# A change to a kernel

A Trainium2 kernel in Tile. Each change is traced through the code before it is run; then its result is given, and at the end why.

## The inputs

The reference program's inputs, by name, type and shape:

~~~text
x: float32 [1250, 768]
src: int32 [20000]
dst: int32 [20000]
L0_gnn_norm_g: float32 [768]
L0_gnn_norm_b: float32 [768]
L0_gnn_W1: float32 [768, 768]
L0_gnn_a_src1: float32 [4, 192]
L0_gnn_a_dst1: float32 [4, 192]
L0_gnn_b1: float32 [768]
L0_gnn_W2: float32 [768, 192]
L0_gnn_a_src2: float32 [2, 96]
L0_gnn_a_dst2: float32 [2, 96]
L0_gnn_b2: float32 [192]
L0_gnn_Wu: float32 [960, 768]
L0_gnn_bu: float32 [768]
L0_mix_w_qkv: float32 [768, 2304]
L0_mix_w_proj: float32 [768, 768]
L0_mix_b_proj: float32 [768]
L0_ffn_router_w: float32 [768, 8]
L0_ffn_w_gate: float32 [8, 768, 768]
L0_ffn_w_up: float32 [8, 768, 768]
L0_ffn_w_down: float32 [8, 768, 768]
L0_ffn_ws_gate: float32 [768, 384]
L0_ffn_ws_up: float32 [768, 384]
L0_ffn_ws_down: float32 [384, 768]
L0_ffn_sg_w: float32 [768, 1]
L0_ffn_sg_b: float32 [1]
~~~

## The kernel

This version passes the check below. Parts that the changes do not touch are left out, as marked.

~~~python
from contextlib import ExitStack
import concourse.bass as bass
import concourse.tile as tile
from concourse import mybir
from concourse.masks import make_identity
from concourse._compat import with_exitstack
F32 = mybir.dt.float32
F16 = mybir.dt.float16
BF16 = mybir.dt.bfloat16
I8 = mybir.dt.int8
I16 = mybir.dt.int16
I32 = mybir.dt.int32
AF = mybir.ActivationFunctionType
ALU = mybir.AluOpType
AX = mybir.AxisListType
PSUM = bass.MemoryType.PSUM
P = 128
TP = 125
NT = 10
N = TP * NT
D = 768
KD = D // P
HALF = D // 2
CHUNKS = [(0, 375), (375, 375), (750, 500)]
EPS = 1e-5
SLOPE = 0.2
H1, C1 = 4, 192
H2, C2 = 2, 96
NH, HD = 12, 64
NPAIR = NH // 2
NE, HID, HS = 8, 768, 384
ECH = 160
CB, CW = 50, 50
HT = NT
PART = 64
NPART = P // PART
NBLK = -(-((NE - 2) * NPART - 2 * (-N // PART)) // NPART)
NSURE = -(-(2 * N + NE * PART // 2) // P)
NSLOT = NBLK * P
CO = H2 * (C2 + 1) + 2 * H2
CG = CO + 2
TINY = 2.0 ** -64
def part_bcast(ap, parts, n):
    return bass.AP(tensor=ap.tensor, offset=ap.offset, ap=[[0, parts], [1, n]])
@with_exitstack
def gps_block(ctx: ExitStack, tc: tile.TileContext, x, src, dst, norm_g, norm_b, W1, a_src1, a_dst1, b1,
# ... lines 47 to 49 left out
    const = ctx.enter_context(tc.tile_pool(name="const", bufs=1, reuse_waits="tile"))
    big = ctx.enter_context(tc.tile_pool(name="big", bufs=1, reuse_waits="tile"))
    dram = ctx.enter_context(tc.tile_pool(name="slots", bufs=1, space=bass.MemoryType.DRAM))
    xd = dram.tile([N, D], F32, name="xd")
    who = dram.tile([NSLOT, 1], I32, name="who")
    ys = dram.tile([NSLOT, D], F32, name="ys")
    xd_t = xd.rearrange("(t p) d -> t p d", p=TP)
    who_b = who.rearrange("(b p) o -> b (p o)", p=P)
    who_p = who.rearrange("(b p) o -> p (b o)", p=P)
    ys_b = ys.rearrange("(b p) d -> b p d", p=P)
    acc = big.tile([TP, NT, D], F32, name="acc")
    x_t = x.rearrange("(t p) d -> p t d", p=TP)
    ident = const.tile([P, P], F32, name="ident")
    make_identity(nc, ident)
    pair_mask = const.tile([P, P], F32, name="pair_mask")
# ... lines 65 to 67 left out
    sgb = const.tile([TP, 1], F32, name="sgb")
    b1w2 = const.tile([TP, CO], F32, name="b1w2")
    ctx_g = ExitStack()
    h1pool = ExitStack()
    h1p = h1pool.enter_context(tc.tile_pool(name="h1p", bufs=1, side="right", reuse_waits="tile"))
    G = h1p.tile([TP, NT, H1, CG], F32, name="G")
    s1 = h1p.tile([TP, NT, 2, H1], F32, name="s1")
    edpool = ExitStack()
    edp = edpool.enter_context(tc.tile_pool(name="edges", bufs=1, side="right", reuse_waits="tile"))
    wg = edp.tile([P, KD, H1 * CG], F32, name="wg")
    steps16 = edp.tile([TP, 2 * CB * HT], F16, name="steps16")
    nc.gpsimd.iota(steps16, pattern=[[1, 2 * CB * HT]], base=0, channel_multiplier=0,
                   allow_small_or_imprecise_dtypes=True)
    ident16 = edp.tile([TP, TP], F16, name="ident16")
    nc.gpsimd.tensor_copy(ident16, ident[:TP, :TP])
    lo = edp.tile([TP, ECH], F32, name="lo")
    lo16 = edp.tile([TP, ECH], F16, name="lo16")
    key = edp.tile([TP, ECH], F32, name="key")
    rel = edp.tile([TP, ECH], F32, name="rel")
    bw = edp.tile([TP, 2, 2 * CG], F32, name="bw")
    bias = edp.tile([TP, 2, HALF], F32, name="bias")
    turned_ = ExitStack()
    xnp = turned_.enter_context(tc.tile_pool(name="xnp", bufs=1, reuse_waits="tile"))
    xnT = xnp.tile([P, KD, N], F32, name="xnT")
    def rsqrt(pool, ve, n, name):
        s = pool.tile([TP, 3, n], F32, name=f"{name}_rs", tag=f"rs{n}")
        r, q, y = (s[:, i, :] for i in range(3))
        nc.scalar.activation(r, ve, AF.Sqrt)
        nc.vector.reciprocal(y, r)
        nc.vector.tensor_mul(q, y, y)
        nc.vector.tensor_mul(q, q, ve)
        nc.vector.tensor_scalar(q, q, -0.5, 1.5, op0=ALU.mult, op1=ALU.add)
        nc.vector.tensor_mul(r, q, y)
        return r
    def moments(pool, srcs, name):
        n = len(srcs)
        mv = pool.tile([TP, n, 2], F32, name=f"{name}_mv", tag=f"mv{n}")
        for i, a in enumerate(srcs):
            st = pool.tile([TP, 2, 6], F32, name=f"{name}_st", tag="ln_st", bufs=4)
            for s in range(2):
                nc.vector.bn_stats(st[:, s, :], a[:, s * HALF:(s + 1) * HALF])
            nc.vector.bn_aggr(mv[:, i, :], st)
        ve = pool.tile([TP, n], F32, name=f"{name}_ve", tag=f"ve{n}")
        nc.vector.tensor_scalar(ve, mv[:, :, 1], EPS, None, op0=ALU.add)
        return mv, rsqrt(pool, ve, n, name)
    tokp = ExitStack()
    p1w_ = tokp.enter_context(tc.tile_pool(name="tokw", bufs=2, side="right", reuse_waits="tile"))
    def norm(t0):
        mv, r = moments(p1w_, [acc[:, t, :] for t in range(t0, t0 + 2)], f"ln1_{t0}")
        ve2 = p1w_.tile([TP, 2], F32, name="ve2")
        nc.vector.tensor_mul(ve2, r, r)
        nc.vector.tensor_mul(ve2, ve2, mv[:, :, 1])
        nc.vector.tensor_scalar(ve2, ve2, EPS, None, op0=ALU.add)
        return mv, r, rsqrt(p1w_, ve2, 2, f"ln2_{t0}")
    with tc.tile_pool(name="ph1", bufs=1, reuse_waits="tile") as p1, tc.tile_pool(name="ph1w", bufs=2, reuse_waits="tile") as p1w, \
            tc.tile_pool(name="ph1ps", bufs=2, space=PSUM, reuse_waits="tile") as ps:
        w2 = p1.tile([C2, 2 * H1, H2 * C2], F32, name="w2")
        nc.sync.dma_start(w2, W2.rearrange("(k p) f -> p k f", p=C2))
        w1_t = W1.rearrange("(k p) f -> p k f", p=P)
        wub = p1.tile([C2, H2, D], F32, name="wub0")
        w1s, w1d = [], []
        for k0 in range(0, KD, 2):
            w1 = p1w.tile([P, 2, D], F32, name="w1", bufs=3)
# ... lines 131 to 133 left out
        for t in range(NT):
            get = nc.gpsimd.dma_start(acc[:, t, :], x_t[:, t, :])
            if t == 0:
                tc.add_manual_dep(get.ins, w1d[1].ins.name, mybir.DependencyInfo(
                    mybir.DependencyClass.Sync, mybir.DependencyReason.DATA), reason="queue order")
        nc.sync.dma_start(wub, Wu[D:D + H2 * C2, :].rearrange("(k p) f -> p k f", p=C2))
        ends_i = p1.tile([ECH // 2, 2, 2 * TP], I32, name="ends_i")
        nc.sync.dma_start(ends_i[:, 0, :], src.rearrange("(r e) -> r e", e=2 * TP))
        nc.sync.dma_start(ends_i[:, 1, :], dst.rearrange("(r e) -> r e", e=2 * TP))
        ra = p1.tile([KD, P], F32, name="ra")
        rb = p1.tile([3 * 2 * H1 + H2, C2], F32, name="rb")
# ... lines 145 to 148 left out
        a2 = p1.tile([C2, 2, H2 * C2], F32, name="a2")
        nc.scalar.dma_start(a2[:, 0, :], part_bcast(a_src2, C2, H2 * C2))
        nc.scalar.dma_start(a2[:, 1, :], part_bcast(a_dst2, C2, H2 * C2))
        nbb = p1.tile([C2, D], F32, name="nbb")
        nc.scalar.dma_start(nbb, part_bcast(norm_b, C2, D))
        br = p1.tile([2, D], F32, name="br")
# ... lines 155 to 157 left out
        def turned(rows, n, w, name):
            pt = ps.tile([P, 4, P], F32, name=f"p_{name}", tag="tr")
            nc.tensor.transpose(pt[:w, 0, :n], rows, ident[:n, :n])
            c = p1.tile([w, n], F32, name=name)
            nc.scalar.copy(c, pt[:w, 0, :n])
            return c
        bc = turned(rb, 3 * 2 * H1 + H2, C2, "bc")
        gb = turned(ra, KD, P, "gb")
        w2x = p1.tile([C2, 2 * H1, CG], F32, name="w2x")
# ... lines 167 to 169 left out
        for j in range(2):
            o = H2 * (C2 + 1) + j * H2
            for k0 in range(0, 2 * H1, 4):
                pr = p1w.tile([C2, 4, H2, C2], F32, name="pr")
# ... lines 174 to 178 left out
        bw1 = p1.tile([C2, KD, 2 * H1], F32, name="bw1")
        for k in range(KD):
            wt = p1w.tile([C2, 2 * H1, P], F32, name="wt")
            for j0 in range(0, 2 * H1, 4):
                pt = ps.tile([P, 4, P], F32, name="p_w1", tag="tr")
# ... lines 184 to 186 left out
            wb1 = p1w.tile([C2, 2 * H1, P], F32, name="wb1", bufs=1)
            nc.vector.tensor_mul(wb1, wt, nbb[:, None, k * P:(k + 1) * P].to_broadcast([C2, 2 * H1, P]))
            nc.vector.tensor_reduce(bw1[:, k, :], wb1, axis=AX.X, op=ALU.add)
            pm = ps.tile([P, 2, 512], F32, name="p_wg", tag="mm", bufs=3)
# ... lines 191 to 197 left out
        bws = p1.tile([C2, 2 * H1], F32, name="bws")
        nc.vector.tensor_reduce(bws, bw1.rearrange("p k j -> p j k"), axis=AX.X, op=ALU.add)
        pb = ps.tile([TP, 2, 512], F32, name="pb", tag="mm", bufs=3)
# ... lines 201 to 206 left out
        ones = p1.tile([P, TP], F32, name="ones")
        nc.gpsimd.memset(ones, 1.0)
        pb2 = ps.tile([TP, 2, 512], F32, name="pb2", tag="mm", bufs=3)
# ... lines 210 to 216 left out
        pb3 = ps.tile([TP, 2, 512], F32, name="pb3", tag="mm", bufs=3)
# ... lines 218 to 224 left out
        src_f = p1.tile([TP, ECH], F32, name="src_f")
        dst_f = p1.tile([TP, ECH], F32, name="dst_f")
        ends_f = p1.tile([ECH // 2, 2, 2 * TP], F32, name="ends_f")
        nc.gpsimd.tensor_copy(ends_f, ends_i)
        for i, cols in enumerate((src_f, dst_f)):
            pe = ps.tile([P, 4, P], F32, name="pe", tag="tr")
# ... lines 231 to 234 left out
        hi = p1.tile([TP, ECH], F32, name="hi")
        nc.vector.tensor_scalar(hi, src_f, float(TP), None, op0=ALU.is_ge)
# ... lines 237 to 241 left out
        base = p1.tile([TP, ECH], F32, name="base")
        nc.gpsimd.iota(base, pattern=[[TP * HT, ECH // 16], [8 * HT, 16]], base=-22 * HT, channel_multiplier=0,
                       allow_small_or_imprecise_dtypes=True)
        nc.vector.tensor_sub(rel, key, base)
    def weights(dst_tile, w):
        nc.sync.dma_start(dst_tile, w.rearrange("(k p) f -> p k f", p=P))
    early = turned_.enter_context(tc.tile_pool(name="early", bufs=1, reuse_waits="tile"))
    gp = ctx_g.enter_context(tc.tile_pool(name="graph", bufs=1, reuse_waits="tile"))
    cntT = gp.tile([TP, NT, N], I16, name="cntT")
    absent = gp.tile([TP, NT, N], I8, name="absent")
    kv_t = w_qkv.rearrange("(k p) (j f) -> p k j f", p=P, j=3)
    wkv0 = early.tile([P, KD, 2, 2 * P], F32, name="wkv0", tag="early")
    for j in range(2):
        nc.sync.dma_start(wkv0[:, :, j, :], kv_t[:, :, j + 1, 0:2 * P])
    with tc.tile_pool(name="cnt", bufs=1, reuse_waits="tile") as cp, \
            tc.tile_pool(name="tokps", bufs=2, space=PSUM, reuse_waits="tile") as ps, \
            tc.tile_pool(name="cntps", bufs=3, space=PSUM, reuse_waits="tile") as pcp:
        zero = cp.tile([P, D], F32, name="zero")
        nc.gpsimd.memset(zero, 0.0)
        nc.sync.dma_start(who_b, zero[:NBLK, :P].bitcast(I32))
        for j in range(NSURE, NBLK):
            nc.sync.dma_start(ys_b[j], zero)
        off = cp.tile([TP, ECH], F32, name="off")
        nc.vector.tensor_scalar(off, rel, 0.0, None, op0=ALU.is_lt)
        nc.vector.scalar_tensor_tensor(off, rel, float(CW * HT), off, op0=ALU.is_ge, op1=ALU.add)
        offs = cp.tile([TP, 2], F32, name="offs")
        nc.vector.tensor_reduce(offs[:, 0:1], off, axis=AX.X, op=ALU.add)
        nc.vector.memset(offs[:, 1:2], 1.0)
        po = ps.tile([P, 4, P], F32, name="po", tag="tr")
        nc.tensor.matmul(po[0:1, 0, 0:1], offs[:, 0:1], offs[:, 1:2], start=True, stop=True)
        off_i = cp.tile([1, 1], I32, name="off_i")
        nc.vector.tensor_copy(off_i, po[0:1, 0, 0:1])
        NB = N // CB
        BC = CB * HT
        firsts = [c // 16 * TP + c % 16 * 8 - 22 for c in range(ECH)]
        reach = [range(max(f, 0) // CB, (min(f + CW, N) - 1) // CB + 1) for f in firsts]
        wide = [cp.tile([TP, 2 * BC], F16, name=f"wide{i}") for i in range(6)]
        for w in wide:
            nc.gpsimd.memset(w[:, BC:], 0.0)
        def counted(b, pc):
            nc.scalar.copy(cntT[:, :, b * CB:(b + 1) * CB], pc[:, :BC].rearrange("p (d h) -> p h d", h=HT))
            for t in range(NT):
                if b * CB < (t + 1) * TP <= (b + 1) * CB:
                    there(t)
        def there(t):
            tok = slice(t * TP, (t + 1) * TP)
            nc.vector.tensor_tensor(cntT[:, t, tok], cntT[:, t, tok], ident[:TP, :TP], ALU.add)
            c16 = c16s[t % 2]
            nc.scalar.copy(c16, cntT[:, :, tok])
            for s0 in range(0, NT, 5):
                pt = ps.tile([P, 8, P], F16, name="ptc", tag="tr")
                for i in range(5):
                    nc.tensor.transpose(pt[:TP, i, :TP], c16[:, s0 + i, :], ident16)
                nc.vector.tensor_scalar(absent[:, t, s0 * TP:(s0 + 5) * TP].rearrange("p (s q) -> p s q", s=5),
                                        pt[:TP, 0:5, :TP], 0.0, -1.0, op0=ALU.is_equal, op1=ALU.mult)
        c16s = [cp.tile([TP, NT, TP], F16, name=f"c16_{i}") for i in range(2)]
        def chunks():
            LB = 8
            open_ = {}
            for c in range(ECH):
                if c % LB == 0:
                    los = cp.tile([TP, LB, TP], F16, name="los", bufs=2)
# ... lines 304 to 307 left out
                for b in reach[c]:
                    new = b not in open_
                    if new:
                        open_[b] = pcp.tile([TP, 512], F32, name="pc")
# ... lines 312 to 320 left out
        for t0 in range(0, NT, 2):
# ... lines 322 to 325 left out
            for i, t in enumerate(ts):
                tok = slice(t * TP, (t + 1) * TP)
                xn = p1w_.tile([TP, D], F32, name="xn")
                nc.vector.tensor_scalar(xn, acc[:, t, :], mv[:, i, 0:1], r[:, i:i + 1], op0=ALU.subtract, op1=ALU.mult)
                nc.gpsimd.tensor_add(acc[:, t, :], acc[:, t, :], bias.rearrange("p s d -> p (s d)"))
                for k0 in range(0, KD, 3):
                    pt = ps.tile([P, 4, P], F32, name="pt", tag="tr")
# ... lines 333 to 335 left out
                for s in range(2):
                    ph = ps.tile([TP, 512], F32, name="ph", tag="mm", bufs=3)
# ... lines 338 to 348 left out
        lof = [cp.tile([TP, TP], F16, name=f"lof{i}") for i in range(2)]
        relg = cp.tile([TP, ECH], F32, name="relg")
        n_off = nc.values_load(off_i[0:1, 0:1], min_val=0, max_val=2 * TP * ECH)
        with tc.If(n_off > 0):
            for b0 in range(0, NB, 2):
                bs = range(b0, min(b0 + 2, NB))
                nc.vector.tensor_scalar(relg, key, float(-b0 * BC), None, op0=ALU.add)
                pcs = [pcp.tile([TP, 512], F32, name="pc") for _ in bs]
# ... lines 357 to 366 left out
    p3 = ctx_g.enter_context(tc.tile_pool(name="gat", bufs=1, reuse_waits="tile"))
    pmx = ctx_g.enter_context(tc.tile_pool(name="gatmax", bufs=2, reuse_waits="tile"))
    ps_m = ctx_g.enter_context(tc.tile_pool(name="gatps", bufs=2, space=PSUM, reuse_waits="tile"))
    W = N // 2
    NH2 = NT // 2
    SPLIT = [(0, W // 2), (W // 2, W - W // 2)]
    def rows(cols, n, name, scale=1.0):
        r = p3.tile([8, N], F32, name=name, tag="rows")
        for j, (c0, cw) in enumerate(CHUNKS):
            pt = ps_m.tile([P, 512], F32, name="m_row", tag="m")
            for i in range(cw // TP):
                nc.tensor.transpose(pt[:n, i * TP:(i + 1) * TP], cols[:, c0 // TP + i, :], ident[:TP, :TP])
            nc.scalar.activation(r[:n, c0:c0 + cw], pt[:n, :cw], AF.Copy, scale=scale)
        d = dram.tile([n, N], F32, name=f"{name}_d")
        nc.gpsimd.dma_start(d, r[:n, :])
        return d
    class Largest:
        def __init__(self, name, ss, sd, H):
            self.name, self.ss, self.sd, self.H = name, ss, sd, H
            self.srow = rows(ss, H, f"{name}_srow", TINY)
            self.mx = p3.tile([TP, NT, H], F32, name=f"{name}_mx")
        def head(self, h):
            self.ssb = pmx.tile([TP, N], F32, name="ssb")
            nc.gpsimd.dma_start(self.ssb, bass.AP(tensor=self.srow.tensor, offset=self.srow.offset + h * N,
                                                ap=[[0, TP], [1, N]]))
        def tile(self, h, dt):
            junk = pmx.tile([TP, N], BF16, name="junk", bufs=1)
            nc.vector.tensor_tensor_reduce(out=junk, in0=self.ssb, in1=absent[:, dt, :], scale=1.0,
                                           scalar=-3.0e38, op0=ALU.add, op1=ALU.max,
                                           accum_out=self.mx[:, dt, h:h + 1])
        def columns(self):
            name, H, ss, sd = self.name, self.H, self.ss, self.sd
            z = p3.tile([TP, NT, H], F32, name=f"{name}_z")
            nc.vector.scalar_tensor_tensor(z, self.mx, 1.0 / TINY, sd, op0=ALU.mult, op1=ALU.add)
            em = p3.tile([TP, NT, H], F32, name=f"{name}_em")
            nc.vector.scalar_tensor_tensor(em, z, SLOPE, z, op0=ALU.mult, op1=ALU.max)
            rc = p3.tile([TP, NT, 2 * H], F32, name=f"{name}_rc")
            nc.vector.tensor_sub(rc[:, :, 0:H], sd, em)
            nc.vector.scalar_tensor_tensor(rc[:, :, H:2 * H], sd, SLOPE, em, op0=ALU.mult, op1=ALU.subtract)
            ss02 = p3.tile([TP, NT, H], F32, name=f"{name}_ss02")
            nc.vector.tensor_scalar(ss02, ss, SLOPE, None, op0=ALU.mult)
            return ss02, rows(rc, 2 * H, f"{name}_rrow")
    with tc.tile_pool(name="ph2", bufs=1, reuse_waits="tile") as p2:
        first = Largest("g1", s1[:, :, 0, :], s1[:, :, 1, :], H1)
        wp = p2.tile([P, KD, D], F32, name="wp")
        weights(wp, w_proj)
        kvb = p2.tile([P, NPAIR, 2, P], F32, name="kvb")
        def elu1(pool, dst_tile, ps_in, shape, tag):
            e = pool.tile(shape, F32, name=f"e_{tag}", tag=f"e_{tag}{shape[1]}")
            nc.scalar.activation(e, ps_in, AF.Exp)
            r = pool.tile(shape, F32, name=f"r_{tag}", tag=f"r_{tag}{shape[1]}")
            nc.scalar.activation(r, ps_in, AF.Relu)
            nc.vector.scalar_tensor_tensor(dst_tile, e, 1.0, r, op0=ALU.min, op1=ALU.add)
        with tc.tile_pool(name="kvw", bufs=2, side="right", reuse_waits="tile") as p2w, tc.tile_pool(name="kvps", bufs=2, space=PSUM, reuse_waits="tile") as ps:
            vss = [p2w.tile([TP, 2, P + 1], F32, name=f"vs{i}", bufs=1) for i in range(3)]
# ... lines 422 to 424 left out
            for pr in range(0, NPAIR, 2):
                wkv = wkv0
                if pr > 0:
                    wkv = (p2w if pr == 2 else early).tile([P, KD, 2, 2 * P], F32, name=f"wkv{pr}", bufs=1,
# ... lines 429 to 431 left out
                pkv = [ps.tile([P, P + 1], F32, name=f"pkv{i}", bufs=1) for i in range(2)]
                for t in range(NT):
                    tok = slice(t * TP, (t + 1) * TP)
                    pp = ps.tile([TP, 2, 2 * P], F32, name="pp", bufs=3)
                    for k in range(KD):
                        nc.tensor.matmul(pp, xnT[:, k, tok], wkv[:, k, :, :], start=(k == 0), stop=(k == KD - 1))
                    ks = p2w.tile([TP, 2 * P], F32, name="ks")
# ... lines 439 to 443 left out
                    for h, dt in todo[:2]:
                        if dt == 0:
                            first.head(h)
                        first.tile(h, dt)
                    del todo[:2]
                for i in range(2):
                    kvs = p2w.tile([P, P + 1], F32, name="kvs")
# ... lines 451 to 454 left out
        with tc.tile_pool(name="qw", bufs=2, reuse_waits="tile") as p2w, tc.tile_pool(name="qps", bufs=2, space=PSUM, reuse_waits="tile") as ps:
            for t0, qt in ((0, 4), (4, 4), (8, 2)):
                qw = qt * TP
                tok = slice(t0 * TP, t0 * TP + qw)
                at = early.tile([P, KD, 2, 2 * P], F32, name="at", tag="early").rearrange("p k j f -> p k (j f)")
                for pr in range(NPAIR):
                    wq = p2w.tile([P, KD, P], F32, name="wq")
                    nc.sync.dma_start(wq, w_qkv[:, pr * P:(pr + 1) * P].rearrange("(k p) f -> p k f", p=P))
                    pq = ps.tile([P, 512], F32, name="pq")
                    for k in range(KD):
                        nc.tensor.matmul(pq[:, :qw], wq[:, k, :], xnT[:, k, tok], start=(k == 0), stop=(k == KD - 1))
                    qs = p2w.tile([P, 4 * TP], F32, name="qs")
                    elu1(p2w, qs[:, :qw], pq[:, :qw], [P, qw], "q")
                    pn = [ps.tile([P, 512], F32, name=f"pn{j}", bufs=1) for j in range(2)]
                    for j in (1, 0):
                        nc.tensor.matmul(pn[j][:, :qw], kvb[:, pr, j, :], qs[:, :qw], start=True, stop=True)
                    z = p2w.tile([P, 4 * TP], F32, name="z", bufs=1)
                    nc.vector.reciprocal(z[:, :qw], pn[1][:, :qw])
                    nc.vector.tensor_mul(at[:, pr, :qw], pn[0][:, :qw], z[:, :qw])
                for i in range(qt):
                    pu = ps.tile([TP, 2, 512], F32, name="pu2", bufs=1)
# ... lines 476 to 481 left out
    def attend(pw, ss, ss02, rrow, H, begin, step, finish, fill=lambda half: None):
        for half in range(2):
            for h in range(H):
                r = pmx.tile([TP, 2, W], F32, name="r", tag="ssb")
# ... lines 486 to 488 left out
                for st in range(NT):
                    ea = pw.tile([TP, W], F32, name="ea", bufs=2)
                    nc.scalar.activation(ea, r[:, 0, :], AF.Exp, bias=ss[:, st, h:h + 1])
                    eb = pw.tile([TP, W], F32, name="eb", bufs=2)
                    nc.scalar.activation(eb, r[:, 1, :], AF.Exp, bias=ss02[:, st, h:h + 1])
                    nc.vector.tensor_max(ea, ea, eb)
                    u = pw.tile([TP, W], F32, name="u", bufs=3)
# ... lines 496 to 500 left out
    wu0 = early.tile([P, KD, 2, 2 * P], F32, name="wu0", tag="early").rearrange("p k j f -> p k (j f)")[:, :, :HALF]
    wu_t = Wu[0:D, :].rearrange("(k p) f -> p k f", p=P)
    nc.sync.dma_start(wu0, wu_t[:, :, :HALF])
    with tc.tile_pool(name="h2p", bufs=1, reuse_waits="tile") as hp, tc.tile_pool(name="gatw", bufs=2, reuse_waits="tile") as pw:
        h2 = hp.tile([TP, NT, CO], F32, name="h2")
        with tc.tile_pool(name="g1ps", bufs=NH2, space=PSUM, reuse_waits="tile") as ps_a:
            def step1(pa, st, h, u):
                for i in range(NH2):
                    nc.tensor.matmul(pa[i][:, :CO + 1], u[:, i * TP:(i + 1) * TP], G[:, st, h, :CO + 1],
                                     start=(st == 0), stop=(st == NT - 1))
            def finish1(pa, half, h):
                for i in range(NH2):
                    t = half * NH2 + i
                    rd = pw.tile([TP, 1], F32, name="rd")
                    nc.vector.reciprocal(rd, pa[i][:, CO:CO + 1])
                    nc.vector.scalar_tensor_tensor(h2[:, t, :], pa[i][:, :CO], rd, b1w2 if h == 0 else h2[:, t, :],
                                                   op0=ALU.mult, op1=ALU.add)
            attend(pw, s1[:, :, 0, :], ss02, rrow, H1,
                   lambda: [ps_a.tile([TP, 512], F32, name="pa") for _ in range(NH2)], step1, finish1)
        h1pool.close()
        fp = ctx.enter_context(tc.tile_pool(name="ffn", bufs=1, side="right", reuse_waits="tile"))
        g2 = fp.tile([TP, NT, 2], F32, name="g2")
        al = fp.tile([TP, NT], F32, name="al")
        slot = fp.tile([TP, 2, NT], I32, name="slot")
        blk = fp.tile([TP, NBLK + 1], I32, name="blk")
        place = fp.tile([TP, NBLK, NPART], I32, name="place")
        ids = fp.tile([P, NBLK], I32, name="ids")
        lg = fp.tile([TP, NT, NE + 1], F32, name="lg")
        rw = fp.tile([P, KD, NE + 1], F32, name="rw")
        nc.scalar.dma_start(rw[:, :, 0:NE], router_w.rearrange("(k p) e -> p k e", p=P))
        nc.scalar.dma_start(rw[:, :, NE:NE + 1], sg_w.rearrange("(k p) e -> p k e", p=P))
        def normed(ts, pw, ps):
            n = len(ts)
            mv = pw.tile([TP, n, 2], F32, name=f"ln3_mv{ts[0]}", bufs=1)
            for i, t in enumerate(ts):
                st = pw.tile([TP, 2, 6], F32, name="ln3_st", bufs=2)
                for s in range(2):
                    nc.vector.bn_stats(st[:, s, :], acc[:, t, s * HALF:(s + 1) * HALF])
                nc.vector.bn_aggr(mv[:, i, :], st)
                yield
            ve = pw.tile([TP, n], F32, name=f"ln3_ve{ts[0]}", bufs=1)
            nc.vector.tensor_scalar(ve, mv[:, :, 1], EPS, None, op0=ALU.add)
            r = rsqrt(pw, ve, n, f"ln3_{ts[0]}")
            yield
            for i, t in enumerate(ts):
                xf = pw.tile([TP, D], F32, name="xf", tag="xf", bufs=2)
                nc.vector.tensor_scalar(xf, acc[:, t, :], mv[:, i, 0:1], r[:, i:i + 1], op0=ALU.subtract, op1=ALU.mult)
                nc.gpsimd.dma_start(xd_t[t], xf)
                for k0 in range(0, KD, 3):
                    pt = ps.tile([P, 512], F32, name="ptf", tag="m")
                    pk = pt.rearrange("p (k q) -> p k q", q=P)
                    for k in range(3):
                        nc.tensor.transpose(pk[:, k, :TP], xf[:, (k0 + k) * P:(k0 + k + 1) * P], ident[:TP, :TP])
                    nc.scalar.copy(xnT[:, k0:k0 + 3, t * TP:(t + 1) * TP], pk[:, 0:3, :TP])
                yield
        def routes(groups, pw, ps):
            pl = ps.tile([P, 512], F32, name="pl", tag="m")
# ... lines 558 to 563 left out
            lr = pw.tile([TP, D], F32, name="lr", tag="xf", bufs=2)[:NE + 1, :6 * TP].rearrange("p (q c) -> p q c", q=2)
            for q, ts in enumerate(groups):
                nc.scalar.copy(lr[:, q, :len(ts) * TP], pl[32 * q:32 * q + NE + 1, :len(ts) * TP])
            pt = ps.tile([P, 512], F32, name="plt", tag="m")
# ... lines 568 to 577 left out
        with tc.tile_pool(name="wup", bufs=1, side="right", reuse_waits="tile") as wp2, \
                tc.tile_pool(name="lnp", bufs=1, side="right", reuse_waits="tile") as lnp, \
                tc.tile_pool(name="wups", bufs=2, space=PSUM, reuse_waits="tile") as ps_u, \
                tc.tile_pool(name="g2ps", bufs=1, space=PSUM, reuse_waits="tile") as ps_a, \
                tc.tile_pool(name="g2ps2", bufs=2, space=PSUM, reuse_waits="tile") as ps_f:
            wus = [wu0, wp2.tile([P, KD, HALF], F32, name="wu1")]
            nc.sync.dma_start(wus[1], wu_t[:, :, HALF:])
            wub = wp2.tile([C2 + 1, H2, D + 1], F32, name="wub")
# ... lines 586 to 590 left out
            def update():
                for t, s in [(t, s) for ts in halves for s in range(2) for t in ts]:
                    pu = ps_u.tile([TP, 512], F32, name="pu")
                    for k in range(KD):
                        nc.tensor.matmul(pu[:, :HALF], xnT[:, k, t * TP:(t + 1) * TP], wus[s][:, k, :],
                                         start=(k == 0), stop=(k == KD - 1))
                        if k % 2:
                            yield
                    av = acc[:, t, s * HALF:(s + 1) * HALF]
                    nc.vector.tensor_add(av, pu[:, :HALF], av)
            parts = update()
            def some(n):
                for _ in range(n):
                    next(parts, None)
            def step2(pa, st, h, u):
                for i, (c0, cw) in enumerate(SPLIT):
                    nc.tensor.matmul(pa[:C2 + 1, i, :cw], h2[:, st, h * (C2 + 1):(h + 1) * (C2 + 1)],
                                     u[:, c0:c0 + cw], start=(st == 0), stop=(st == NT - 1))
            def finish2(pa, half, h):
                numT = pw.tile([C2 + 1, W], F32, name="numT")
                for i, (c0, cw) in enumerate(SPLIT):
                    nc.scalar.copy(numT[:, c0:c0 + cw], pa[:C2 + 1, i, :cw])
                for i in range(NH2):
                    t = half * NH2 + i
                    rd = pw.tile([TP, 1], F32, name="rd")
                    for s, w in ((1, HALF + 1), (0, HALF)):
                        pm = ps_f.tile([P, 512], F32, name="pm")
# ... lines 618 to 625 left out
            for h in range(H2):
                second.head(h)
                for t in range(NT):
                    second.tile(h, t)
# ... lines 630 to 633 left out
            def ahead():
                ts = halves[0]
                yield from normed(ts, lnp, ps_m)
                yield from routes((ts[:3], ts[3:]), lnp, ps_m)
            others = ahead()
            count = iter(range(NT * H2 * 2))
            def fill(half):
                if half == 1:
                    next(others, None)
                some(1 if half == 1 else next(count) % 2)
            attend(pw, second.ss, ss02, rrow, H2, lambda: ps_a.tile([P, 2, 512], F32, name="pn2"), step2, finish2,
# ... lines 645 to 648 left out
            wsg = [early.tile([P, KD, 2, 2 * P], F32, name="wsg", tag="early").rearrange("p k j f -> p (k j f)")[
# ... lines 650 to 652 left out
    nh = HS // P
    xpool = ctx.enter_context(tc.tile_pool(name="xpool", bufs=1, side="right", reuse_waits="tile"))
    hTs_s = xpool.tile([P, nh, N], F32, name="hTs_s")
    wsd = xpool.tile([P, nh, D], F32, name="wsd")
    wa = ctx.enter_context(tc.tile_pool(name="wa", bufs=1, side="right", reuse_waits="tile"))
    rings = [wa.tile([P, 2, KD, D], F32, name=f"w{n}") for n in "gu"]
    sh = ExitStack()
    shp = sh.enter_context(tc.tile_pool(name="shared", bufs=1, reuse_waits="tile"))
    wsg.append(shp.tile([P, KD, HS], F32, name="wsu"))
    nc.sync.dma_start(wsg[1], ws_up.rearrange("(k p) f -> p k f", p=P))
    nc.sync.dma_start(wsd, ws_down.rearrange("(k p) f -> p k f", p=P))
    sact = sh.enter_context(tc.tile_pool(name="sact", bufs=2, reuse_waits="tile"))
    sps = sh.enter_context(tc.tile_pool(name="sps", bufs=2, space=PSUM, reuse_waits="tile"))
    with tc.tile_pool(name="fln", bufs=2, reuse_waits="tile") as pw, tc.tile_pool(name="flnps", bufs=2, space=PSUM, reuse_waits="tile") as ps:
        tri = pw.tile([TP, 2, TP], F32, name="tri", bufs=1)
# ... lines 668 to 670 left out
        steps = pw.tile([TP, NE, -(-N // PART)], F32, name="steps", bufs=1)
        nc.gpsimd.iota(steps, pattern=[[0, NE], [PART, -(-N // PART)]], base=0, channel_multiplier=0,
                       allow_small_or_imprecise_dtypes=True)
        jb = pw.tile([TP, NBLK * NPART, NE], F32, name="jb", bufs=1)
        nc.gpsimd.iota(jb, pattern=[[1, NBLK * NPART], [0, NE]], base=0, channel_multiplier=0,
                       allow_small_or_imprecise_dtypes=True)
        odd = pw.tile([TP, -(-NBLK // 2), 2], F32, name="odd", bufs=1)
        nc.gpsimd.iota(odd, pattern=[[0, -(-NBLK // 2)], [1, 2]], base=0, channel_multiplier=0,
                       allow_small_or_imprecise_dtypes=True)
        rev = pw.tile([TP, NT, NE], F32, name="rev", bufs=1)
        nc.gpsimd.iota(rev, pattern=[[0, NT], [-1, NE]], base=NE, channel_multiplier=0,
                       allow_small_or_imprecise_dtypes=True)
        number = pw.tile([TP, NT], I32, name="number", bufs=1)
        nc.gpsimd.iota(number, pattern=[[TP, NT]], base=0, channel_multiplier=1)
# ... lines 685 to 690 left out
        mx = pw.tile([TP, NT], F32, name="r_mx", bufs=1)
        nc.vector.tensor_reduce(mx, lg[:, :, 0:NE], axis=AX.X, op=ALU.max)
        pb = pw.tile(S3, F32, name="r_p", bufs=1)
        nc.vector.tensor_sub(pb, lg[:, :, 0:NE], mx[:, :, None].to_broadcast(S3))
        nc.scalar.activation(pb, pb, AF.Exp)
        nc.vector.tensor_reduce(mx, pb, axis=AX.X, op=ALU.add)
# ... lines 697 to 699 left out
        for r in range(2):
            m = pw.tile([TP, NT], F32, name=f"r_m{r}", bufs=1)
            nc.vector.tensor_reduce(m, pb, axis=AX.X, op=ALU.max)
            o = pw.tile(S3, F32, name=f"r_o{r}", bufs=1)
            nc.vector.tensor_tensor(o, pb, m[:, :, None].to_broadcast(S3), ALU.is_equal)
            nc.vector.tensor_mul(o, o, rev)
            f = pw.tile([TP, NT], F32, name=f"r_f{r}", bufs=1)
# ... lines 707 to 712 left out
        both = pw.tile(S3, F32, name="both", bufs=1)
        nc.vector.tensor_add(both, hot[0], hot[1])
        pc = ps.tile([P, 512], F32, name="pc", tag="m")[:TP, :2 * NT * NE].rearrange("p (i t e) -> p i t e", i=2, e=NE)
        for i in range(2):
            nc.tensor.matmul(pc[:, i], tri[:, i, :], both, start=True, stop=True)
        seen = pw.tile([TP, NT + 1, NE], F32, name="seen", bufs=1)
# ... lines 719 to 721 left out
        cmp = pw.tile([TP, NE, -(-N // PART)], F32, name="cmp", bufs=1)
        nc.vector.tensor_tensor(cmp, seen[:, NT, :, None].to_broadcast([TP, NE, -(-N // PART)]), steps, ALU.is_gt)
        nb = pw.tile([TP, NE], F32, name="nb", bufs=1)
        nc.vector.tensor_reduce(nb, cmp, axis=AX.X, op=ALU.add)
        nc.vector.tensor_scalar(nb, nb, float(NPART), None, op0=ALU.max)
        sb = pw.tile([TP, NE + 1], F32, name="sb", bufs=1)
# ... lines 728 to 730 left out
        first = pw.tile(S3, F32, name="first", bufs=1)
# ... lines 732 to 734 left out
        at = pw.tile([TP, 2, NT], F32, name="at", bufs=1)
        for r in range(2):
            pick = pw.tile(S3, F32, name="pick")
# ... lines 738 to 741 left out
        for t in range(NT):
            for r in range(2):
                put = nc.gpsimd.indirect_dma_start(
                    out=who, out_offset=bass.IndirectOffsetOnAxis(ap=slot[:, r, t:t + 1], axis=0),
                    in_=number[:, t:t + 1], in_offset=None, bounds_check=NSLOT - 1, oob_is_err=False)
                for p in puts:
# ... lines 748 to 750 left out
        for p in puts:
            tc.add_manual_dep(get.ins, p.ins.name, mybir.DependencyInfo(
                mybir.DependencyClass.Sync, mybir.DependencyReason.DATA), reason="all slots")
        ends = pw.tile([TP, NBLK * NPART, NE], F32, name="ends", bufs=1)
        nc.vector.tensor_tensor(ends, jb, sb[:, None, 1:NE + 1].to_broadcast([TP, NBLK * NPART, NE]), ALU.is_ge)
        pe = pw.tile([TP, NBLK, NPART], F32, name="pe", bufs=1)
        nc.vector.tensor_reduce(pe, ends.rearrange("p (b i) e -> p b i e", i=NPART), axis=AX.X, op=ALU.add)
        nc.vector.tensor_scalar(pe, pe, float(NE - 1), None, op0=ALU.min)
        be = pw.tile([TP, NBLK + 1], F32, name="be", bufs=1)
# ... lines 760 to 766 left out
        den = pw.tile([TP, NT], F32, name="r_den", bufs=1)
# ... lines 768 to 770 left out
        rest = pw.tile([TP, NT], F32, name="rest", bufs=1)
# ... lines 772 to 775 left out
        for c0, cw in CHUNKS:
            for f in range(nh):
                pg = sps.tile([P, 512], F32, name="pg")
                pu = sps.tile([P, 512], F32, name="pu3")
# ... lines 780 to 783 left out
                sg = sact.tile([P, 512], F32, name="sgs")
# ... lines 785 to 790 left out
    wb = blocks.enter_context(tc.tile_pool(name="wb", bufs=1, reuse_waits="tile"))
    fw = blocks.enter_context(tc.tile_pool(name="fw", bufs=1, reuse_waits="tile"))
    with tc.tile_pool(name="fps", bufs=1, space=PSUM, reuse_waits="tile") as ps:
        n_part = nc.values_load(blk[0:1, NBLK:NBLK + 1], min_val=0, max_val=NBLK * NPART)
        two = range(2)
        rings.append(wb.tile([P, 2, KD, D], F32, name="wd"))
        xin = [xpool.tile([P, D], F32, name=f"xin{i}") for i in two]
        xTs = [fw.tile([P, KD, P], F32, name=f"xT{i}") for i in two]
        hs = [fw.tile([P, D], F32, name=f"h{i}") for i in two]
        hTs = [fw.tile([P, KD, P], F32, name=f"hT{i}") for i in two]
        yo = [fw.tile([P, D], F32, name=f"y{i}") for i in two]
        ptr = [ps.tile([P, 3, P], F32, name=f"ptr{i}") for i in two]
        pgs = [ps.tile([P, 512], F32, name=f"pgb{i}") for i in two]
        pus = [ps.tile([P, 512], F32, name=f"pub{i}") for i in two]
        pd = ps.tile([P, 2, 512], F32, name="pdb")
        experts, spots = {}, {}
        def gather(j):
            if j < NBLK:
                nc.gpsimd.indirect_dma_start(
                    out=xin[j % 2], out_offset=None, in_=xd,
                    in_offset=bass.IndirectOffsetOnAxis(ap=ids[:, j:j + 1], axis=0),
                    bounds_check=N - 1, oob_is_err=False)
        def fetch(j, i):
            if j >= NBLK:
                return
            if i == 0:
                experts[j] = nc.sync.value_load(blk[0:1, j:j + 1], min_val=0, max_val=NE - 1)
            w = (w_gate, w_up, w_down)[i]
            nc.sync.dma_start(rings[i][:, j % 2], w[bass.ds(experts[j], 1)].rearrange("o (k p) f -> p (o k) f", p=P))
        def places(j):
            at = [j % 2] * NPART
            if j > 0:
                for i in range(NPART - 1):
                    at[i] = nc.tensor.value_load(place[0:1, j, i:i + 1], min_val=0, max_val=1)
            spots[j] = at
        def product(j, i, pt, rows, s):
            for k in range(KD):
                for q, at in enumerate(spots[j]):
                    part = slice(q * PART, (q + 1) * PART)
                    w = rings[i][:, at] if isinstance(at, int) else rings[i][:, bass.ds(at, 1)].rearrange(
                        "p o k f -> p (o k) f")
                    nc.tensor.matmul(pt[part, :HALF], rows[:, k, part], w[:, k, s * HALF:(s + 1) * HALF],
                                     start=(k == 0), stop=(k == KD - 1))
        def turned(dst, src):
            for i in two:
                for k in range(3):
                    nc.tensor.transpose(ptr[i][:, k, :], src[:, (3 * i + k) * P:(3 * i + k + 1) * P], ident)
                nc.scalar.copy(dst[:, 3 * i:3 * i + 3, :], ptr[i])
        def rows(j):
            turned(xTs[j % 2], xin[j % 2])
        def hidden(j):
            turned(hTs[j % 2], hs[j % 2])
        def gate(j, s):
            h = hs[j % 2][:, s * HALF:(s + 1) * HALF]
            product(j, 0, pgs[s], xTs[j % 2], s)
            nc.scalar.activation(h, pgs[s][:, :HALF], AF.Sigmoid)
            nc.vector.tensor_mul(h, h, pgs[s][:, :HALF])
        def up(j, s):
            h = hs[j % 2][:, s * HALF:(s + 1) * HALF]
            product(j, 1, pus[s], xTs[j % 2], s)
            nc.vector.tensor_mul(h, h, pus[s][:, :HALF])
        def down(j):
            y = yo[j % 2]
            for s in two:
                product(j, 2, pd[:, s], hTs[j % 2], s)
            nc.vector.tensor_copy(y.rearrange("p (s d) -> p s d", s=2), pd[:, :, :HALF])
            nc.scalar.dma_start(ys_b[j], y)
        for j in two:
            gather(j)
            for i in range(2):
                fetch(j, i)
            if j == 0:
                fetch(j, 2)
        places(0)
        rows(0)
        for j in range(NSURE):
            gate(j, 0)
# ... lines 868 to 870 left out
            if j > 0 and j + 1 < NSURE + 1:
                fetch(j + 1, 0)
            if j + 1 < NSURE:
                places(j + 1)
            for s in two:
                up(j, s)
            if j > 0 and j + 1 < NSURE + 1:
                fetch(j + 1, 1)
            gather(j + 2) if j + 2 < NSURE + 1 else None
            if j + 1 < NSURE:
                rows(j + 1)
            if j > 0:
                down(j - 1)
                fetch(j, 2)
        hidden(NSURE - 1)
        down(NSURE - 1)
        fetch(NSURE, 2)
        with ExitStack() as deeper:
            for j in range(NSURE, NBLK):
                deeper.enter_context(tc.If(n_part > j * NPART))
                gather(j + 1)
# ... lines 892 to 895 left out
                fetch(j + 1, 0)
                for s in two:
                    up(j, s)
                fetch(j + 1, 1)
                hidden(j)
                down(j)
                fetch(j + 1, 2)
    blocks.close()
    out_t = out.rearrange("(t p) d -> p t d", p=TP)
    with tc.tile_pool(name="comb", bufs=1, reuse_waits="tile") as cb, tc.tile_pool(name="cps", bufs=3, space=PSUM, reuse_waits="tile") as ps:
        ygs = [cb.tile([TP, D], F32, name=f"yg{i}") for i in range(2 * NT)]
        for t in range(NT):
            for r in range(2):
                nc.gpsimd.indirect_dma_start(
                    out=ygs[2 * t + r], out_offset=None, in_=ys,
                    in_offset=bass.IndirectOffsetOnAxis(ap=slot[:, r, t:t + 1], axis=0),
                    bounds_check=NSLOT - 1, oob_is_err=False)
        for t in range(NT):
            pd = ps.tile([TP, 2, 512], F32, name="pds")
            for s in range(2):
                for f in range(nh):
                    nc.tensor.matmul(pd[:, s, :HALF], hTs_s[:, f, t * TP:(t + 1) * TP],
                                     wsd[:, f, s * HALF:(s + 1) * HALF], start=(f == 0), stop=(f == nh - 1))
            av = acc[:, t, :].rearrange("p (s d) -> p s d", s=2)
            nc.vector.scalar_tensor_tensor(av, pd[:, :, :HALF], al[:, t:t + 1], av, op0=ALU.mult, op1=ALU.add)
            for r in range(2):
                nc.vector.scalar_tensor_tensor(acc[:, t, :], ygs[2 * t + r], g2[:, t, r:r + 1], acc[:, t, :],
                                               op0=ALU.mult, op1=ALU.add)
            nc.sync.dma_start(out_t[:TP - 5, t, :], acc[:TP - 5, t, :])
            nc.scalar.dma_start(out_t[TP - 5:, t, :], acc[TP - 5:, t, :])
_G, _M, _F = "L0_gnn_", "L0_mix_", "L0_ffn_"
_INS = ["x", "src", "dst"] + [_G + n for n in (
# ... lines 928 to 930 left out
def kernel(**inputs):
# ... lines 932 to 937 left out
    for name in _INS:
        a = _np.ascontiguousarray(inputs[name])
        arrays[f"in_{name}_dram"] = a
        args.append(nc.dram_tensor(f"in_{name}_dram", a.shape, mybir.dt.from_np(a.dtype), kind="ExternalInput").ap())
    args.append(nc.dram_tensor("out_0_dram", (N, D), F32, kind="ExternalOutput").ap())
# ... lines 943 to 947 left out
~~~

## The check

Each version is built for the chip and then run in the instruction-level simulator with its race detector on. The run must end, and the outputs must be finite and agree with the reference within bounds. A version can fail by a data race, a semaphore race, a deadlock, NaN or inf, wrong values, a read of memory that it has not written, or a refusal by the build. The simulator fills memory that was never written with NaN and refuses most reads of bytes that still belong to an earlier tile. Tile gives a tile its slot at its first write; tiles of one tag take their slots in the order in which the code first writes them, while other ready work may be reordered; a deadlock over slots is found when the kernel is built. The race detector takes semaphore waits and drains, with what follows from them, as order. Queue order serves between TensorE's matmuls and transposes, except in the row-tile case below; on another engine it does not order a compute instruction's write after an earlier compute instruction's read, whatever the distance. It also counts as data races, when nothing orders them, two engines on one PSUM bank and 32-partition quadrant, reads included; two matmuls from different row tiles of one tiling mode into one bank and quadrant; and two Pool instructions in which different Q7 cores both read or both write the same 16 partitions, the cores being counted from each operand's start partition. A wait on an engine's compute instruction covers its earlier compute instructions. Most reads of SBUF or PSUM bytes last written under another tensor's name are refused, padding included.

## Change 1, to the kernel above

~~~diff
--- before.py
+++ after.py
@@ -51,12 +51,11 @@
     big = ctx.enter_context(tc.tile_pool(name="big", bufs=1, reuse_waits="tile"))
     dram = ctx.enter_context(tc.tile_pool(name="slots", bufs=1, space=bass.MemoryType.DRAM))
     xd = dram.tile([N, D], F32, name="xd")
-    who = dram.tile([NSLOT, 1], I32, name="who")
-    ys = dram.tile([NSLOT, D], F32, name="ys")
+    who = dram.tile([NSLOT, 2], I32, name="who")
+    ys = dram.tile([2 * N + P - TP, D], F32, name="ys")
     xd_t = xd.rearrange("(t p) d -> t p d", p=TP)
     who_b = who.rearrange("(b p) o -> b (p o)", p=P)
-    who_p = who.rearrange("(b p) o -> p (b o)", p=P)
-    ys_b = ys.rearrange("(b p) d -> b p d", p=P)
+    who_p = who.rearrange("(b p) o -> p b o", p=P)
     acc = big.tile([TP, NT, D], F32, name="acc")
     x_t = x.rearrange("(t p) d -> p t d", p=TP)
     ident = const.tile([P, P], F32, name="ident")
@@ -256,11 +255,12 @@
     with tc.tile_pool(name="cnt", bufs=1, reuse_waits="tile") as cp, \
             tc.tile_pool(name="tokps", bufs=2, space=PSUM, reuse_waits="tile") as ps, \
             tc.tile_pool(name="cntps", bufs=3, space=PSUM, reuse_waits="tile") as pcp:
-        zero = cp.tile([P, D], F32, name="zero")
-        nc.gpsimd.memset(zero, 0.0)
-        nc.sync.dma_start(who_b, zero[:NBLK, :P].bitcast(I32))
-        for j in range(NSURE, NBLK):
-            nc.sync.dma_start(ys_b[j], zero)
+        nobody = cp.tile([NBLK, P, 2], I32, name="nobody")
+        nc.gpsimd.iota(nobody, pattern=[[0, P], [2 * N, 2]], base=0, channel_multiplier=0)
+        nc.sync.dma_start(who_b, nobody.rearrange("b p o -> b (p o)"))
+        rest = cp.tile([P - TP, D], F32, name="rest")
+        nc.gpsimd.memset(rest, 0.0)
+        nc.sync.dma_start(ys[2 * N:, :], rest)
         off = cp.tile([TP, ECH], F32, name="off")
         nc.vector.tensor_scalar(off, rel, 0.0, None, op0=ALU.is_lt)
         nc.vector.scalar_tensor_tensor(off, rel, float(CW * HT), off, op0=ALU.is_ge, op1=ALU.add)
@@ -524,7 +524,7 @@
         slot = fp.tile([TP, 2, NT], I32, name="slot")
         blk = fp.tile([TP, NBLK + 1], I32, name="blk")
         place = fp.tile([TP, NBLK, NPART], I32, name="place")
-        ids = fp.tile([P, NBLK], I32, name="ids")
+        ids = fp.tile([P, NBLK, 2], I32, name="ids")
         lg = fp.tile([TP, NT, NE + 1], F32, name="lg")
         rw = fp.tile([P, KD, NE + 1], F32, name="rw")
         nc.scalar.dma_start(rw[:, :, 0:NE], router_w.rearrange("(k p) e -> p k e", p=P))
@@ -680,8 +680,9 @@
         rev = pw.tile([TP, NT, NE], F32, name="rev", bufs=1)
         nc.gpsimd.iota(rev, pattern=[[0, NT], [-1, NE]], base=NE, channel_multiplier=0,
                        allow_small_or_imprecise_dtypes=True)
-        number = pw.tile([TP, NT], I32, name="number", bufs=1)
-        nc.gpsimd.iota(number, pattern=[[TP, NT]], base=0, channel_multiplier=1)
+        number = pw.tile([TP, 2, NT, 2], I32, name="number", bufs=1)
+        for r in range(2):
+            nc.gpsimd.iota(number[:, r], pattern=[[TP, NT], [r * N, 2]], base=0, channel_multiplier=1)
         for ts in (range(NH2, NH2 + 3), range(NH2 + 3, NT)):
             for _ in normed(ts, pw, ps):
                 pass
@@ -743,7 +744,7 @@
             for r in range(2):
                 put = nc.gpsimd.indirect_dma_start(
                     out=who, out_offset=bass.IndirectOffsetOnAxis(ap=slot[:, r, t:t + 1], axis=0),
-                    in_=number[:, t:t + 1], in_offset=None, bounds_check=NSLOT - 1, oob_is_err=False)
+                    in_=number[:, r, t, :], in_offset=None, bounds_check=NSLOT - 1, oob_is_err=False)
                 for p in puts:
                     tc.declare_no_dep(put.ins, p.ins, reason="slots differ")
                 puts.append(put)
@@ -805,14 +806,11 @@
         pd = ps.tile([P, 2, 512], F32, name="pdb")
         experts, spots = {}, {}
         def gather(j):
-            if j < NBLK:
-                nc.gpsimd.indirect_dma_start(
-                    out=xin[j % 2], out_offset=None, in_=xd,
-                    in_offset=bass.IndirectOffsetOnAxis(ap=ids[:, j:j + 1], axis=0),
-                    bounds_check=N - 1, oob_is_err=False)
+            nc.gpsimd.indirect_dma_start(
+                out=xin[j % 2], out_offset=None, in_=xd,
+                in_offset=bass.IndirectOffsetOnAxis(ap=ids[:, j, 0:1], axis=0),
+                bounds_check=N - 1, oob_is_err=False)
         def fetch(j, i):
-            if j >= NBLK:
-                return
             if i == 0:
                 experts[j] = nc.sync.value_load(blk[0:1, j:j + 1], min_val=0, max_val=NE - 1)
             w = (w_gate, w_up, w_down)[i]
@@ -854,75 +852,89 @@
             for s in two:
                 product(j, 2, pd[:, s], hTs[j % 2], s)
             nc.vector.tensor_copy(y.rearrange("p (s d) -> p s d", s=2), pd[:, :, :HALF])
-            nc.scalar.dma_start(ys_b[j], y)
+            nc.gpsimd.indirect_dma_start(
+                out=ys, out_offset=bass.IndirectOffsetOnAxis(ap=ids[:, j, 1:2], axis=0),
+                in_=y, in_offset=None, bounds_check=2 * N - 1, oob_is_err=False)
+        def shared(t, banks):
+            for s, pt in enumerate(banks):
+                half = slice(s * HALF, (s + 1) * HALF)
+                for f in range(nh):
+                    nc.tensor.matmul(pt[:TP, :HALF], hTs_s[:, f, t * TP:(t + 1) * TP], wsd[:, f, half],
+                                     start=(f == 0), stop=(f == nh - 1))
+                nc.vector.scalar_tensor_tensor(acc[:, t, half], pt[:TP, :HALF], al[:, t:t + 1], acc[:, t, half],
+                                               op0=ALU.mult, op1=ALU.add)
         for j in two:
             gather(j)
             for i in range(2):
                 fetch(j, i)
-            if j == 0:
-                fetch(j, 2)
+        fetch(0, 2)
         places(0)
         rows(0)
         for j in range(NSURE):
+            more = j + 1 < NSURE
             gate(j, 0)
             if j > 0:
                 hidden(j - 1)
             gate(j, 1)
-            if j > 0 and j + 1 < NSURE + 1:
+            if j > 0 and more:
                 fetch(j + 1, 0)
-            if j + 1 < NSURE:
+            if more:
                 places(j + 1)
             for s in two:
                 up(j, s)
-            if j > 0 and j + 1 < NSURE + 1:
+            if j > 0 and more:
                 fetch(j + 1, 1)
-            gather(j + 2) if j + 2 < NSURE + 1 else None
-            if j + 1 < NSURE:
+            if j + 2 < NSURE:
+                gather(j + 2)
+            if more:
                 rows(j + 1)
             if j > 0:
                 down(j - 1)
                 fetch(j, 2)
         hidden(NSURE - 1)
+        shared(0, pgs)
+        shared(1, pus)
         down(NSURE - 1)
-        fetch(NSURE, 2)
         with ExitStack() as deeper:
             for j in range(NSURE, NBLK):
                 deeper.enter_context(tc.If(n_part > j * NPART))
-                gather(j + 1)
+                gather(j)
+                for i in range(3):
+                    fetch(j, i)
                 places(j)
                 rows(j)
                 for s in two:
                     gate(j, s)
-                fetch(j + 1, 0)
                 for s in two:
                     up(j, s)
-                fetch(j + 1, 1)
                 hidden(j)
                 down(j)
-                fetch(j + 1, 2)
     blocks.close()
     out_t = out.rearrange("(t p) d -> p t d", p=TP)
     with tc.tile_pool(name="comb", bufs=1, reuse_waits="tile") as cb, tc.tile_pool(name="cps", bufs=3, space=PSUM, reuse_waits="tile") as ps:
-        ygs = [cb.tile([TP, D], F32, name=f"yg{i}") for i in range(2 * NT)]
+        ygs = [cb.tile([P, 2, D], F32, name=f"yg{t}") for t in range(NT)]
         for t in range(NT):
-            for r in range(2):
-                nc.gpsimd.indirect_dma_start(
-                    out=ygs[2 * t + r], out_offset=None, in_=ys,
-                    in_offset=bass.IndirectOffsetOnAxis(ap=slot[:, r, t:t + 1], axis=0),
-                    bounds_check=NSLOT - 1, oob_is_err=False)
-        for t in range(NT):
-            pd = ps.tile([TP, 2, 512], F32, name="pds")
-            for s in range(2):
-                for f in range(nh):
-                    nc.tensor.matmul(pd[:, s, :HALF], hTs_s[:, f, t * TP:(t + 1) * TP],
-                                     wsd[:, f, s * HALF:(s + 1) * HALF], start=(f == 0), stop=(f == nh - 1))
-            av = acc[:, t, :].rearrange("p (s d) -> p s d", s=2)
-            nc.vector.scalar_tensor_tensor(av, pd[:, :, :HALF], al[:, t:t + 1], av, op0=ALU.mult, op1=ALU.add)
-            for r in range(2):
-                nc.vector.scalar_tensor_tensor(acc[:, t, :], ygs[2 * t + r], g2[:, t, r:r + 1], acc[:, t, :],
-                                               op0=ALU.mult, op1=ALU.add)
+            nc.sync.dma_start(ygs[t], bass.AP(tensor=ys.tensor, offset=ys.offset + t * TP * D,
+                                              ap=[[D, P], [N * D, 2], [1, D]]))
+        def store(t):
             nc.sync.dma_start(out_t[:TP - 5, t, :], acc[:TP - 5, t, :])
             nc.scalar.dma_start(out_t[TP - 5:, t, :], acc[TP - 5:, t, :])
+        done = []
+        for t in range(2, NT):
+            pd = ps.tile([TP, 2, 512], F32, name="pds")
+            shared(t, [pd[:, s, :] for s in range(2)])
+            if t == NT - 1:
+                store(t)
+            if t < 3:
+                continue
+            for u in range(2 * (t - 3), min(2 * (t - 3) + 2, NT)):
+                for r in range(2):
+                    nc.vector.scalar_tensor_tensor(acc[:, u, :], ygs[u][:TP, r, :], g2[:, u, r:r + 1], acc[:, u, :],
+                                                   op0=ALU.mult, op1=ALU.add)
+                if u < NT - 1:
+                    done.append(u)
+            while done and done[0] <= t:
+                store(done.pop(0))
 _G, _M, _F = "L0_gnn_", "L0_mix_", "L0_ffn_"
 _INS = ["x", "src", "dst"] + [_G + n for n in (
     "norm_g", "norm_b", "W1", "a_src1", "a_dst1", "b1", "W2", "a_src2", "a_dst2", "b2", "Wu", "bu")] + [
~~~

### Trace

1. The diff, hunk by hunk.
- Hunk 1: `who` becomes [NSLOT, 2]; `ys` becomes [2N+3, D] = [2503, 768]; `who_p` becomes "p b o"; `ys_b` goes.
- Hunk 2: `zero` and its DMAs go; new `nobody` (iota, DMA to `who_b`) and `rest` (memset, DMA to `ys[2500:]`) in pool `cnt`.
- Hunk 3: `ids` becomes [P, NBLK, 2].
- Hunk 4: `number` becomes [TP, 2, NT, 2], two iotas.
- Hunk 5: the scatter into `who` reads `number[:, r, t, :]`.
- Hunk 6: `gather` and `fetch` lose the NBLK guards; `gather` indexes by `ids[:, j, 0:1]`.
- Hunk 7: `down` scatters `y` into `ys` by `ids[:, j, 1:2]`; new `shared`; prefetch limits; `shared(0, pgs)`, `shared(1, pus)`; the `If` bodies fetch their own block; the combine loop is rewritten with `store`.

2. Constants. NPART = 2; -N // PART = -20, so NBLK = ceil((12 + 40)/2) = 26; NSURE = ceil(2756/128) = 22; NSLOT = 3328.

3. `nobody`: [26, 128, 2] I32, 1 KiB a partition, Pool writing SBUF, legal. `pattern=[[0, P], [2 * N, 2]]` gives (0, 2500) for every slot. The DMA moves 26 × 256 words into `who_b`, which is 26 × 256. An unused slot therefore gathers row 0 of `xd` and scatters to row 2500. `bounds_check=2 * N - 1` is 2499 with `oob_is_err=False`, so that write is dropped.

4. `rest`: [3, 768], zeroed, written to rows 2500..2502. Does the name clash with `rest` in pool `fln`? That tile is in another pool and its Python name is rebound later, so the two stay apart.

5. `number`: for r = 0 the pair is (p + 125t, p + 125t); for r = 1 it is (p + 125t, p + 125t + 1250). Both iotas start at partition 0, so the same Q7 cores write the same partitions, into disjoint bytes. Column 0 is the token, column 1 its row in `ys`: token + r·N. The scatter source is 125 × 2 words and a row of `who` holds 2 words. The load of `ids` from `who_p` is among the left-out lines; shapes [128, 26, 2] agree on both sides, and the manual dependency "all slots" remains.

6. Is every row of `ys` that the combine reads written? The access pattern `[[D, P], [N * D, 2], [1, D]]` at offset t·125·D reads rows 125t + p and 1250 + 125t + p for p in 0..127. At t = 0: rows 0..127 and 1250..1377. At t = 9: rows 1125..1252 and 2375..2502; 2502 is the last row of the 2503. Rows 0..2499 each come from one (token, r) slot, written by `down` of that slot's block; blocks 22..25 run under `n_part > j * NPART` when they hold used parts. Rows 2500..2502 come from `rest`. Indices in one scatter are unique apart from the dropped 2500s. The removed zeroing of `ys_b[22..25]` has no remaining reader.

7. Prefetch indices. Prologue: `gather(0)`, `gather(1)`, `fetch(0..1, 0..1)`, `fetch(0, 2)`. Trip j = 1: `fetch(2, 0)` overwrites ring slot 0 after `gate(1, 1)`, which may still read slot 0 through `place`; the order of code is write after read. Trip j = 19: `gather(21)`. Trip j = 21: `more` is false; `down(20)`, then `fetch(21, 2)`. `experts[j]` is set by `fetch(j, 0)` before its other uses. In the `If` body for j = 22, the three fetches write slot 0 while slot 1 keeps block 21's weights for the part that `place` selects; for j = 23 slot 1 is overwritten after block 22 is finished in code. The largest index is 25 < NBLK, so the removed guards are not needed.

8. `shared(0, pgs)` and `shared(1, pus)`: output `pt[:125, :384]` fp32, within one bank, `start=(f == 0)` over nh = 3. The last earlier readers of `pgs` and `pus` are `gate(21, s)` and `up(21, s)` on the same tiles, tracked by Tile. The `scalar_tensor_tensor` has one PSUM tensor input, as the Trainium skill's page "PSUM — Partial Sum Buffer" allows; `al[:, t:t + 1]` is a pointer scalar. A later `gate(22, s)` begins with `start=(k == 0)` on each 64-partition half, clearing those quadrants' bits. `hTs_s`, `wsd` and `al` are written before the blocks.

9. Space in `comb`: 10 tiles of 2 × 768 × 4 = 6144 B, 61,440 B, the same as the former 20 × 3072 B. PSUM `pds` remains 2 banks × 3.

10. The combine loop by hand.
- t = 2: `shared(2)`, then `continue`.
- t = 3: `shared(3)`; u = 0, 1 added; both stored.
- t = 4: u = 2, 3; stored after their shared terms.
- t = 5: u = 4, 5; stored.
- t = 6: u = 6, 7; 6 stored; 7 is held since 7 > 6.
- t = 7: `shared(7)`; u = 8, 9 added; only 8 is appended, since `u < NT - 1` fails for 9; 7 stored, 8 held.
- t = 8: `shared(8)`; `range(10, 10)` is empty; 8 stored.
- t = 9: `shared(9)`; `if t == NT - 1: store(t)`; `range(12, 10)` is empty.

11. Does `store(9)` leave before the expert terms of tile 9 are added? Those terms are added at t = 7, earlier in code, and `shared(9)` comes on the line above the store. Each of the ten tiles gets one shared term and two expert terms and is stored once. For tiles 7, 8 and 9 the order of the additions differs, which changes rounding only.

12. Order on `ys`. Successive scatters write the same DRAM tile and no `declare_no_dep` is added for them, so Tile orders write after write, and the ten reads on the sync queue after the last scatter, including those in the `If` blocks, which are scheduled as closed units. The Trainium skill's page "DMA: Bandwidth & Descriptors" warns that a queue does not order two DMAs; the order here comes from completion semaphores. The hand-built access pattern names `ys.tensor`, so its reads carry the tile's name. The `rest` DMA touches rows 2500..2502 only. `yo[j % 2]` is rewritten two blocks later, after the scatter that reads it.

13. Weighing. No step reaches a fault. The riskiest new access is the read of `ys` at t = 9, which runs three rows past row 2499; `nc.sync.dma_start(ys[2 * N:, :], rest)` and the shape `2 * N + P - TP` close it. Next come the unused slots, closed by `bounds_check=2 * N - 1`. A refusal of the strided index columns of `ids` or a race on `ys` remains possible, and the Trainium skill does not say more on either. The forecast is a pass.

Verdict before the run: it passes the check (chance of passing: 77 in 100).

### Result

The version passed the check. It also gave the right result on a Trainium2 chip.

## Why change 1 passed

A near version produced NaN or inf:

~~~text
NonfiniteError: ys_65 has 2304 nan elements, 1.171875%
~~~

From that version to this one:

~~~diff
--- before.py
+++ after.py
@@ -259,4 +259,7 @@
         nc.gpsimd.iota(nobody, pattern=[[0, P], [2 * N, 2]], base=0, channel_multiplier=0)
         nc.sync.dma_start(who_b, nobody.rearrange("b p o -> b (p o)"))
+        rest = cp.tile([P - TP, D], F32, name="rest")
+        nc.gpsimd.memset(rest, 0.0)
+        nc.sync.dma_start(ys[2 * N:, :], rest)
         off = cp.tile([TP, ECH], F32, name="off")
         nc.vector.tensor_scalar(off, rel, 0.0, None, op0=ALU.is_lt)
~~~

The easiest place to break is the new combine load. Its pattern `[[D, P], [N * D, 2], [1, D]]` takes 128 rows a tile, while a tile holds only `TP` = 125 tokens. At t = 9 the second half starts at row 1250 + 1125 = 2375 and ends at row 2502. The scatter in `down` never writes past row 2499, because of `bounds_check=2 * N - 1`, so rows 2500..2502 have no writer among the blocks. `nc.gpsimd.memset(rest, 0.0)` and `nc.sync.dma_start(ys[2 * N:, :], rest)` fill them.

The near version lacks those lines. Its message counts 2304 NaN elements in `ys_65`, which is 3 × 768. The share 1.171875% is 2304 of 128 × 2 × 768 = 196,608, the size of one `ygs` load, so the load is likely that of t = 9; the message names no instruction.

The deciding rule comes from the check and the message: unwritten memory holds NaN, and a load that reads such NaN as float32 from a DRAM tile fails the run. The additions read only `ygs[u][:TP, r, :]`, so by the code those three rows reach no output; no chip run of the near version is shown.

The trace in hindsight. Step 6 decided it: it ran the load to row 2502 at t = 9 and named `rest` as the writer of rows 2500..2502. Step 13 ranked that access first. Step 5 rested on left-out lines for the load of `ids`, and step 8 for the writes of `hTs_s` and `al`. Step 6 assumed, from left-out routing lines, one distinct slot for each token and r. Steps 3 and 12 guessed that out-of-bound indices are dropped and that Tile orders the accesses to `ys`. The pass settles, for this run, the doubts on the strided columns of `ids` and on a race on `ys`.

To carry over. When a load is widened to 128 partitions over tiles of fewer rows, compute the last row that the last trip reads and find the line that writes each extra row, even if no later instruction uses it.
